# A change to a kernel

A Trainium2 kernel in raw Bass. Each change is traced through the code before it is run; then its result is given, and at the end why.

## The inputs

From the reference program:

~~~python
kernel_name = 'mk_vit_tower_cls_d1_tok_img2048_r4_5ffa75'
~~~

The reference program's inputs, by name, type and shape:

~~~text
x: float32 [8, 256, 64, 2]
cls_tok: float32 [1, 1, 512]
L0_tok_log_dt: float32 [256]
L0_tok_B_ri: float32 [256, 64, 2]
L0_tok_inv_A_real: float32 [256, 64]
L0_tok_A_imag: float32 [256, 64]
L0_attn_c_attn_w: float32 [576, 512]
L0_attn_c_attn_b: float32 [576]
L0_attn_c_proj_w: float32 [512, 512]
L0_attn_c_proj_b: float32 [512]
L0_ffn_router_w: float32 [32, 512]
L0_ffn_expert_bias: float32 [32]
L0_ffn_gate_w: float32 [32, 256, 512]
L0_ffn_up_w: float32 [32, 256, 512]
L0_ffn_down_w: float32 [32, 512, 256]
L0_ffn_shared_gate_w: float32 [256, 512]
L0_ffn_shared_up_w: float32 [256, 512]
L0_ffn_shared_down_w: float32 [512, 256]
~~~

## The kernel

This version passes the check below. Parts that the changes do not touch are left out, as marked.

~~~python
from contextlib import ExitStack
import numpy as np
import concourse.bass as bass
from concourse import mybir
NCH = 8
SEQ = 512
DM = 512
HD = 32
EPS = 1e-5
NEXP = 32
FF = 256
ALPHA = 7.0
NT = 17
TOKENS = 128 * (NT - 1) + NCH
SLOTS = TOKENS * 4 // 128 + NEXP
NS = SLOTS + 5
# ... lines 17 to 26 left out
    done(V.scalar_tensor_tensor(out=t, in0=k, scalar=-LN2_HI, in1=t, op0=ALU.mult, op1=ALU.add))
    done(V.scalar_tensor_tensor(out=t, in0=k, scalar=-LN2_LO, in1=t, op0=ALU.mult, op1=ALU.add))
# ... lines 29 to 35 left out
        done(V.scalar_tensor_tensor(out=k, in0=k, scalar=1 / fact[n], in1=t, op0=ALU.add, op1=ALU.mult))
    done(V.scalar_tensor_tensor(out=out, in0=k, scalar=1.0, in1=scale.bitcast(mybir.dt.float32), op0=ALU.add, op1=ALU.mult))
def ssm_stage(nc, T, H, preload):
# ... lines 39 to 48 left out
    with ExitStack() as ctx:
        sb = lambda name, shape, dt=f32: ctx.enter_context(nc.sbuf_tensor(name, shape, dt))
        sem = lambda name: ctx.enter_context(nc.semaphore(name))
# ... lines 52 to 124 left out
            def done(ins):
                steps[0] += 1
                ins.then_inc(dve_step, 1)
                dve.wait_ge(dve_step, steps[0])
# ... lines 129 to 214 left out
def attention_inputs(nc, ctx, T, H):
# ... lines 216 to 222 left out
    tiles = {n: ctx.enter_context(nc.sbuf_tensor("at_" + n, s, mybir.dt.float32)) for n, s in shapes.items()}
    loads = [(t[:], T[n].partition_broadcast(128) if n == "bo" else T[n]) for n, t in tiles.items()]
    return tuple(tiles.values()), loads + [(H[:, NT - 1, :], T["cls"].partition_broadcast(128))]
def attention_stage(nc, T, H, inputs):
    f32, bf16, fr = mybir.dt.float32, mybir.dt.bfloat16, mybir.dt.float32r
    ALU, ACT, AX = mybir.AluOpType, mybir.ActivationFunctionType, mybir.AxisListType
    KC = DM // 128
    NB = 4
    STEPS = 2 * NB
    ITERS = NCH // NB
    GROUPS = 4 * STEPS
    NK = 1 + 2 * 128
    CLS = 2 * NCH
    SCALE = float(HD) ** -0.5
# ... lines 237 to 259 left out
    with ExitStack() as ctx:
        sb = lambda name, shape, dt=f32: ctx.enter_context(nc.sbuf_tensor("at_" + name, shape, dt))
        pb = lambda name, shape, dt=f32: ctx.enter_context(nc.psum_tensor("at_" + name, shape, dt))
        sem = lambda name: ctx.enter_context(nc.semaphore("at_" + name))
        watt, wo, bias, bo, ident, maskf, selh, selv, quad = inputs
# ... lines 265 to 268 left out
        mv = sb("mv", [128, 2, 2])
        ve = sb("ve", [128, 2])
        rstd = sb("rstd", [128, 2])
# ... lines 272 to 280 left out
        xT = sb("xT", [128, KC, 128])
# ... lines 282 to 300 left out
        xn_ready = sem("xn_ready")
# ... lines 302 to 317 left out
        with nc.Block() as block:
            @block.tensor
            def _(pe):
# ... lines 321 to 337 left out
                with pe.Fori(0, ITERS) as it:
                    def project_in(b):
                        for p in range(2):
                            bank, uses = transposed(it, ("x", b, p))
                            pe.wait_ge(xn_ready, it * (2 * NB) + 2 * b + p + 2)
                            pe.wait_ge(tp_free[bank], uses)
# ... lines 344 to 346 left out
                            last.then_inc(tp_full[bank], 1)
                        for p in range(2):
                            bank, uses = transposed(it, ("x", b, p))
                            pe.wait_ge(tp_free[bank], uses + 1)
# ... lines 351 to 360 left out
                        bank, uses = transposed(it, ("v", b, 0))
                        pe.wait_ge(qk_free, it * QK_USES + QK[("qkv", b, 5)] + 3)
                        pe.wait_ge(tp_free[bank], uses)
# ... lines 364 to 366 left out
                        last.then_inc(tp_full[bank], 1)
                    def scores(n, j):
                        b, p, g = n // 2, n % 2, 4 * n + j
                        for m in range(4):
                            pe.wait_ge(exp_done, it * (4 * GROUPS) + 4 * g + m + 1)
# ... lines 372 to 382 left out
                            nc.tensor.matmul(S[m][:, keys - 128:keys], identb[:], maskb[:], start=False, stop=True,
                                             skip_group_check=True).then_inc(sc_full, 1)
                    def transpose_probs(g):
                        n, j = divmod(g, 4)
                        pe.wait_ge(exp_done, it * (4 * GROUPS) + 4 * g + 8)
                        for kc in range(1 + n % 2):
                            bank, uses = transposed(it, ("p", g, kc))
                            pe.wait_ge(tp_free[bank], uses)
# ... lines 391 to 393 left out
                            last.then_inc(tp_full[bank], 1)
                        pe.wait_ge(tp_full[bank], uses)
                        pe.sem_inc(pg_read, 1)
                    def context(n):
                        b, p = n // 2, n % 2
                        bank, uses = transposed(it, ("r", n, 0))
                        pe.wait_ge(rec_ready, it * STEPS + n + 1)
                        pe.wait_ge(p0_done, it * GROUPS + 4 * n + 6)
                        pe.wait_ge(tp_free[bank], uses)
                        pe.sem_inc(turn, 1)
                        nc.tensor.transpose(tp[bank][:, 0:128], r2[:, n % 2, :], ident[:]).then_inc(tp_full[bank], 1)
# ... lines 405 to 414 left out
                        pe.wait_ge(tp_free[bank], uses + 1)
# ... lines 416 to 449 left out
            def _(act):
                A = nc.scalar
                A.copy(wh[:], watt[:]).then_inc(wh_ready, 1)
                A.copy(oh[:], wo[:]).then_inc(wh_ready, 1)
                act.wait_ge(cls_step, 1)
                A.copy(xT[:], tp[0][:].rearrange("p (k t) -> p k t", k=KC)).then_inc(act_step, 1)
# ... lines 456 to 463 left out
                A.activation(kT[:, 1, 0:1], qk[:, 0:1], ACT.Identity, bias=bias[:, 4:5]).then_inc(act_step, 1)
                A.activation(v0[:], qk[:, 128:256], ACT.Identity, bias=bias[:, 5:6]).then_inc(act_step, 1)
# ... lines 466 to 468 left out
                with act.Fori(0, ITERS) as it:
                    def evacuate(use, dst, view):
                        bank, uses = transposed(it, use)
                        if bank == 0:
                            act.wait_ge(tp_full[0], uses)
                            A.copy(dst, view(tp[0])).then_inc(tp_free[0], 1)
                    def project_in(b):
                        for p in range(2):
                            bank, uses = transposed(it, ("x", b, p))
                            act.wait_ge(tp_full[bank], uses)
                            A.copy(xh[:, :, 128 * p:128 * p + 128],
                                   tp[bank][:].rearrange("p (k t) -> p k t", k=KC)).then_inc(xh_ready, 1)
                        for m in range(6):
# ... lines 482 to 489 left out
                            if m < 4:
                                A.activation(qT[:, b % 2, m, :], src, ACT.Identity, bias=bias[:, m:m + 1],
                                             scale=SCALE).then_inc(qk_free, 1)
                            else:
                                dst = kT[:, b % 2, 1:NK] if m == 4 else vT[:]
                                A.activation(dst, src, ACT.Identity, bias=bias[:, m:m + 1]).then_inc(qk_free, 1)
                        evacuate(("v", b, 0), vtok[:, b % 2], lambda t: t[:, 0:256].rearrange("p (k d) -> p k d", k=2)[:, :, 0:HD])
                    def probs(n, j):
                        g = 4 * n + j
                        act.wait_ge(pg_read, it * GROUPS + g + 1)
                        act.wait_ge(p0_done, it * GROUPS + g + 1)
                        for m in range(4):
                            keys = 129 if n % 2 == 0 else NK
                            act.wait_ge(max_done, it * (4 * GROUPS) + 4 * g + m + 1)
# ... lines 504 to 513 left out
                    def context(n):
# ... lines 515 to 517 left out
                        A.copy(rb[:], qk[:]).then_inc(qk_free, 1)
                    def split_context(n):
                        act.wait_ge(ctx_ready, it * STEPS + n + 2)
                        A.copy(ch[:], ctxT[:]).then_inc(ch_ready, 1)
# ... lines 522 to 536 left out
            def _(dve):
# ... lines 538 to 544 left out
                def moments(tiles, count):
# ... lines 546 to 549 left out
                    for q in range(len(tiles)):
                        V.bn_aggr(mv[:, q, :], st6[:, q, :]).then_inc(aggr, 1)
                    dve.wait_ge(aggr, count)
                    dve.sem_inc(dve_turn, 1)
                    V.tensor_scalar(ve[:, 0:len(tiles)], mv[:, 0:len(tiles), 1], 1.0, EPS, ALU.mult, ALU.add).then_inc(var_ready, 1)
                def normalize(q, h):
                    V.tensor_scalar(xn[:, q, :], h, mv[:, q, 0:1], rstd[:, q:q + 1], ALU.subtract, ALU.mult).then_inc(xn_ready, 1)
# ... lines 557 to 560 left out
                V.tensor_tensor(wl[:], watt[:], wh[:].bitcast(f32), ALU.subtract).then_inc(wl_ready, 1)
# ... lines 562 to 565 left out
                V.tensor_tensor(H[:, CLS, :], H[:, CLS, :], bo[:], ALU.add).then_inc(dve_step, 1)
                dve.wait_ge(dve_step, 3)
                V.tensor_tensor(H[:, CLS, :], H[:, CLS, :], qk[:], ALU.add).then_inc(dve_step, 1)
# ... lines 569 to 572 left out
                with dve.Fori(0, ITERS) as it:
                    def evacuate(use, dst, view):
                        bank, uses = transposed(it, use)
# ... lines 576 to 580 left out
                    def batch_moments(b):
                        k = it * (2 * NB) + 2 * b
                        dve.wait_ge(xn_ready, k + 1)
                        dve.sem_inc(dve_turn, 1)
                        moments([tile(b, 0), tile(b, 1)], k + 3)
                    def rows(b):
                        k = it * (2 * NB) + 2 * b
                        dve.wait_ge(rstd_ready, it * NB + b + 2)
                        for p in range(2):
                            if b == 0:
                                dve.wait_ge(cls_step, 1)
                            else:
                                bank, uses = transposed(it, ("x", b - 1, p))
                                dve.wait_ge(tp_full[bank], uses)
                            dve.sem_inc(dve_turn, 1)
                            normalize(p, tile(b, p))
                    def first_column(g):
# ... lines 598 to 600 left out
                        dve.wait_ge(exp_done, it * (4 * GROUPS) + 4 * g + 8)
# ... lines 602 to 604 left out
                    def project_in(b):
                        for p in range(2):
                            bank, uses = transposed(it, ("x", b, p))
                            dve.wait_ge(xh_ready, it * (2 * NB) + 2 * b + p + 1)
                            part = xh[:, :, 128 * p:128 * p + 128]
                            V.tensor_tensor(xl[:, :, 128 * p:128 * p + 128],
                                            tp[bank][:].rearrange("p (k t) -> p k t", k=KC), part.bitcast(f32),
                                            ALU.subtract).then_inc(tp_free[bank], 1)
                        evacuate(("v", b, 0), vtok[:, b % 2], lambda t: t[:, 0:256].rearrange("p (k d) -> p k d", k=2)[:, :, 0:HD])
                    def maxima(n, j):
                        g = 4 * n + j
                        for m in range(4):
                            keys = 129 if n % 2 == 0 else NK
                            dve.wait_ge(sc_full, it * (4 * GROUPS) + 4 * g + m + 1)
                            dve.wait_ge(exp_done, it * (4 * GROUPS) + 4 * g + m + 1)
# ... lines 620 to 627 left out
                    def reciprocals(n):
                        dve.wait_ge(exp_done, it * (4 * GROUPS) + 16 * n + 16 + 4)
# ... lines 630 to 635 left out
                    def split_context(n):
                        dve.wait_ge(ch_ready, it * STEPS + n + 1)
                        dve.sem_inc(dve_turn, 1)
                        V.tensor_tensor(cl[:], ctxT[:], ch[:].bitcast(f32), ALU.subtract).then_inc(ctx_split, 1)
# ... lines 640 to 674 left out
            def _(pool):
                P = nc.gpsimd
# ... lines 677 to 680 left out
                P.tensor_scalar(bias[:, 0:4], bias[:, 0:4], SCALE, None, ALU.mult).then_inc(pool_step, 2)
# ... lines 682 to 684 left out
                P.tensor_tensor(ol[:], wo[:], oh[:].bitcast(f32), ALU.subtract).then_inc(wl_ready, 1)
# ... lines 686 to 689 left out
                with pool.Fori(0, ITERS) as it:
                    def rows(b):
                        for p in range(2):
                            k = it * (2 * NB) + 2 * b + p
                            pool.wait_ge(xn_ready, k + 2)
                            pool.sem_inc(pool_turn, 1)
                            h = H[:, bass.ds(k, 1), :].rearrange("q o d -> q (o d)")
                            P.tensor_tensor(h, h, bo[:], ALU.add).then_inc(hb_ready, 1)
                    def split_keys(b):
                        pool.wait_ge(qk_free, it * QK_USES + QK[("qkv", b, 5)] + 3)
                        pool.sem_inc(pool_turn, 1)
                        P.tensor_copy(qh[:, b % 2], qT[:, b % 2, :, 128:256]).then_inc(high_ready, 1)
                        P.tensor_copy(kp[:, 0], kT[:, b % 2]).then_inc(high_ready, 1)
                        pool.wait_ge(high_ready, it * (3 * NB) + 3 * b + 2)
                        pool.sem_inc(pool_turn, 1)
                        P.tensor_tensor(ql[:, b % 2], qT[:, b % 2, :, 128:256], qh[:, b % 2].bitcast(f32), ALU.subtract)
                        P.tensor_tensor(kp[:, 1], kT[:, b % 2], kp[:, 0].bitcast(f32), ALU.subtract).then_inc(high_ready, 1)
                        pool.wait_ge(high_ready, it * (3 * NB) + 3 * b + 3)
                        pool.sem_inc(pool_turn, 1)
                        for part, k_ in enumerate((kh, kl)):
                            P.tensor_tensor(k_[:, b % 2], kp[:, part].bitcast(f32).unsqueeze(1).to_broadcast([128, 4, NK + 1]),
                                            quad[:].unsqueeze(2).to_broadcast([128, 4, NK + 1]), ALU.mult).then_inc(keys_ready, 1)
# ... lines 712 to 715 left out
                        split_keys(b)
def route_stage(nc, T, H, slot_info, slot_rows):
    f32, bf16, i32, u32 = mybir.dt.float32, mybir.dt.bfloat16, mybir.dt.int32, mybir.dt.uint32
    ALU, ACT, AX = mybir.AluOpType, mybir.ActivationFunctionType, mybir.AxisListType
    KC = DM // 128
# ... lines 721 to 728 stand in the diff
        sb = lambda name, shape, dt=f32: ctx.enter_context(nc.sbuf_tensor("rt_" + name, shape, dt))
        sem = lambda name: ctx.enter_context(nc.semaphore("rt_" + name))
        ident = sb("ident", [128, 128])
        upf = sb("upf", [128, 128])
        upper = sb("upper", [128, 128], bf16)
        onesb = sb("onesb", [128, 128], bf16)
        iota = sb("iota", [128, 128])
        rowid = sb("rowid", [128, 1])
        isrow = sb("isrow", [128, 1])
        rw = sb("rw", [128, KC, NE])
        eb = sb("eb", [128, NE])
        sgu = sb("sgu", [128, KC, 2 * FF])
        sdn = sb("sdn", [128, FC, DM])
        mhalf = sb("mhalf", [128, 1])
        zero = sb("zero", [128, DM + NE])
        st6 = sb("st6", [128, NT, 6])
        mv = sb("mv", [128, NT, 2])
        ve = sb("ve", [128, NT])
        rstd = sb("rstd", [128, NT])
# ... lines 748 to 754 stand in the diff
        top = sb("top", [128, NT, 8])
        topi = sb("topi", [128, NT, 8], u32)
        topf = sb("topf", [128, NT, 8])
        pick = sb("pick", [128, NT, 4, NE], bf16)
        mask = sb("mask", [128, NT, NE], bf16)
        tsum = sb("tsum", [128, NT, 1])
        cnt = sb("cnt", [128, 6, NE])
        cnti = sb("cnti", [128, NE], i32)
# ... lines 763 to 782 stand in the diff
        tab, rowp = bank[6], bank[7]
        in_ready, w_ready, zero_done, x2_done, acc_done = (sem(n) for n in ("in_ready", "w_ready", "zero_done", "x2_done", "acc_done"))
# ... lines 785 to 791 stand in the diff
        gu_full, gu_taken, gate_ready, silu_ready, act_ready = (sem(n) for n in ("gu_full", "gu_taken", "gate_ready", "silu_ready", "act_ready"))
        y_full, y_taken, down_done = sem("y_full"), sem("y_taken"), sem("down_done")
        info_ready, row_full, rank_read = sem("info_ready"), sem("row_full"), sem("rank_read")
        with nc.Block() as block:
            @block.sync
            def _(sp):
                for dst, name in ((ident[:], "ident"), (upf[:], "upper"), (iota[:], "iota"), (rowid[:], "rowid"), (isrow[:], "isrow")):
                    sp.dma_start(dst, T[name]).then_inc(in_ready, 16)
                sp.dma_start(rw[:], T["router"]).then_inc(in_ready, 16)
# ... lines 801 to 805 left out
                sp.dma_start(T["acc"][TOKENS:TOKENS + 128, :], zero[:, 0:DM]).then_inc(zero_done, 16)
                sp.wait_ge(probs_ready, 1)
                for t in range(NT):
                    n = 128 if t < CLS else TOKENS - 128 * CLS
                    sp.dma_start(T["x2"][128 * t:128 * t + n, :], xa[0:n, t, :]).then_inc(x2_done, 16)
                for t in range(NT):
                    n = 128 if t < CLS else TOKENS - 128 * CLS
                    sp.wait_ge(y_taken, t + 1)
                    sp.dma_start(T["acc"][128 * t:128 * t + n, :], H[0:n, t, :]).then_inc(acc_done, 16)
                sp.wait_ge(zero_done, 32)
                sp.wait_ge(x2_done, 16 * NT)
                sp.wait_ge(acc_done, 16 * NT)
            @block.tensor
            def _(pe):
                M = nc.tensor.matmul
# ... lines 821 to 827 stand in the diff
                            last = nc.tensor.transpose(tx[t % 2][:, 128 * kc:128 * kc + 128],
                                                       xa[:, t, 128 * kc:128 * kc + 128], ident[:])
# ... lines 830 to 858 stand in the diff
                    n = 128 * len(tiles)
                    if q:
                        pe.wait_ge(gu_taken, q)
                    for m in range(2 * FC):
                        for kc in range(KC):
                            last = M(gu[m][:, 0:n], sgu[:, kc, 128 * m:128 * m + 128],
                                     xT[:, kc, 128 * tiles[0]:128 * tiles[0] + n], start=(kc == 0), stop=(kc == KC - 1))
                    last.then_inc(gu_full, 1)
                def down(q):
                    pe.wait_ge(act_ready, q + 1)
                    for k, t in enumerate(GROUPS[q]):
                        if t >= 2:
                            pe.wait_ge(y_taken, t - 1)
                        for c in range(FC):
                            last = M(yb[t % 2][:], actT[q % 2][:, c, 128 * k:128 * k + 128], sdn[:, c, :],
                                     start=(c == 0), stop=(c == FC - 1))
                        last.then_inc(y_full, 1)
                    pe.wait_ge(y_full, GROUPS[q][-1] + 1)
# ... lines 877 to 888 stand in the diff
                gate_up(2)
                pe.wait_ge(mask_ready, 1)
                flat = mask[:].rearrange("p t e -> p (t e)")
                M(rank[0][:], upper[:], flat[:, 0:512], start=True, stop=False, skip_group_check=True)
                for d in range(1, NT - 1):
                    M(rank[0][:, NE * d:512], onesb[:], flat[:, 0:512 - NE * d], start=False, stop=(d == NT - 2),
                      skip_group_check=True)
                M(rank[1][:, 0:NE], upper[:], mask[:, NT - 1, :], start=True, stop=False, skip_group_check=True)
                for t in range(NT - 1):
                    M(rank[1][:, 0:NE], onesb[:], mask[:, t, :], start=False, stop=(t == NT - 2), skip_group_check=True)
                for t in range(NT):
                    last = M(rank[1][:, NE:2 * NE], onesb[:], mask[:, t, :], start=False, stop=(t == NT - 1),
                             skip_group_check=True)
                last.then_inc(rank_full, 1)
# ... lines 903 to 915 stand in the diff
                             skip_group_check=True)
                last.then_inc(row_full, 1)
# ... lines 918 to 946 stand in the diff
                steps = [0]
                def done(ins):
                    steps[0] += 1
                    ins.then_inc(dve_step, 1)
                    dve.wait_ge(dve_step, steps[0])
# ... lines 952 to 957 left out
                def moments(part):
                    for t in part:
                        V.bn_stats(st6[:, t, :], H[:, t, :]).then_inc(dve_step, 1)
                    steps[0] += len(part)
                    dve.wait_ge(dve_step, steps[0])
                    for t in part:
                        V.bn_aggr(mv[:, t, :], st6[:, t, :]).then_inc(dve_step, 1)
                    steps[0] += len(part)
                    dve.wait_ge(dve_step, steps[0])
# ... lines 967 to 976 stand in the diff
                    if k >= 1:
                        normalize(k - 1)
                dve.wait_ge(in_ready, 7 * 16)
                V.tensor_copy(upper[:], upf[:])
                def clipped(q):
                    n = 128 * len(GROUPS[q])
                    dve.wait_ge(gu_full, q + 1)
                    if q:
                        dve.wait_ge(silu_ready, q)
                    for c in range(FC):
                        last = V.tensor_scalar(gc[:, c, 0:n], gu[c][:, 0:n], -ALPHA, ALPHA, ALU.max, ALU.min)
                    last.then_inc(gate_ready, 1)
                    for c in range(FC):
                        last = V.tensor_scalar(uc[:, c, 0:n], gu[FC + c][:, 0:n], -ALPHA, ALPHA, ALU.max, ALU.min)
                    last.then_inc(gu_taken, 1)
                    dve.wait_ge(gu_taken, q + 1)
# ... lines 993 to 1013 stand in the diff
                exponential(V, done, e, e, s, p, scale)
                done(V.tensor_scalar(s, e, 2.0, None, ALU.add))
                done(V.reciprocal(s2, s))
                done(V.tensor_tensor(s, e, s2, ALU.mult))
# ... lines 1018 to 1031 left out
                done(V.tensor_tensor(w[0][:], score[:], eb[:].unsqueeze(1).to_broadcast([128, NT, NE]), ALU.add))
# ... lines 1033 to 1043 left out
                for k in range(4):
                    V.tensor_tensor(pick[:, :, k, :], iota[:, 0:NE].unsqueeze(1).to_broadcast([128, NT, NE]),
                                    topf[:, :, k:k + 1].to_broadcast([128, NT, NE]), ALU.is_equal).then_inc(dve_step, 1)
# ... lines 1047 to 1059 left out
                V.tensor_tensor(xa[:, :, DM:], w[1][:], tsum[:].to_broadcast([128, NT, NE]), ALU.mult).then_inc(probs_ready, 1)
# ... lines 1061 to 1063 left out
                done(V.tensor_copy(n_, rank[1][:, NE:2 * NE]))
# ... lines 1065 to 1068 left out
                for k in range(5):
                    d = 1 << k
                    V.tensor_copy(dst[:, 0:d], src[:, 0:d])
                    done(V.tensor_tensor(dst[:, d:], src[:, d:], src[:, :NE - d], ALU.add))
                    src, dst = dst, (tmp_ if dst is end_ else end_)
                end_ = src
                done(V.tensor_tensor(cnt[:, 4, :], end_, tiles_, ALU.subtract))
                done(V.tensor_scalar(cnt[:, 4, :], cnt[:, 4, :], 128.0, None, ALU.mult))
                V.tensor_tensor(w[0][:, 0:NT - 1, :], rank[0][:].rearrange("p (t e) -> p t e", e=NE),
                                cnt[:, 4, :].unsqueeze(1).to_broadcast([128, NT - 1, NE]), ALU.add)
                V.tensor_tensor(w[0][:, NT - 1, :], rank[1][:, 0:NE], cnt[:, 4, :], ALU.add).then_inc(rank_read, 1)
                dve.wait_ge(rank_read, 1)
# ... lines 1081 to 1089 left out
                V.tensor_copy(posf[:, 0].rearrange("p t k -> p (t k)"), pi(1))
                done(V.tensor_copy(posf[:, 1].rearrange("p t k -> p (t k)"), pi(2)))
                V.tensor_scalar(posf[:, 0, CLS, :], posf[:, 0, CLS, :], 1.0, isrow[:], ALU.add, ALU.mult).then_inc(dve_step, 1)
                steps[0] += 1
                dve.wait_ge(dve_step, steps[0])
                V.tensor_scalar(posf[:, 0, CLS, :], posf[:, 0, CLS, :], -1.0, None, ALU.add).then_inc(pos_ready, 1)
                dve.wait_ge(pos_ready, 1)
                V.tensor_scalar(info[:, 0, :], end_, rowid[:], None, ALU.is_le)
                done(V.tensor_scalar(info[:, 1, :], tiles_, 0.0, None, ALU.is_gt))
# ... lines 1099 to 1116 stand in the diff
                V.tensor_scalar(spare[:], rowid[:], float(TOKENS + 128), None, ALU.add).then_inc(dve_step, 1)
                steps[0] += 1
                dve.wait_ge(dve_step, steps[0])
                done(V.scalar_tensor_tensor(out=tabf[:, 2, :], in0=tabf[:, 0, :], scalar=spare[:], in1=tabf[:, 1, :],
                                            op0=ALU.mult, op1=ALU.add))
                done(V.tensor_copy(slot_rows[:], tabf[:, 2, :]))
                dve.wait_ge(row_full, 1)
                V.tensor_scalar(infor[:, 0, :], rowp[0:1, 0:128], float(NE - 1), None, ALU.min)
                done(V.tensor_scalar(infor[:, 3, :], rowp[0:1, 0:128], float(NE), None, ALU.is_lt))
# ... lines 1126 to 1139 left out
            def _(pool):
                P = nc.gpsimd
                pool.wait_ge(dve_step, 2)
                for k, part in enumerate(STATS):
                    r = slice(part[0], part[-1] + 1)
# ... lines 1145 to 1156 stand in the diff
    KC = DM // 128
    FC = FF // 128
    ITERS = SLOTS // UN
    WCOLS = KC * 2 * FF + FC * DM
    assert UN == WBUF and SLOTS % UN == 0
    with ExitStack() as ctx:
        sb = lambda name, shape, dt=f32: ctx.enter_context(nc.sbuf_tensor("ex_" + name, shape, dt))
        sem = lambda name: ctx.enter_context(nc.semaphore("ex_" + name))
        ident = sb("ident", [128, 128])
# ... lines 1166 to 1168 left out
        xg = [sb(f"xg{n}", [128, DM + NEXP]) for n in range(4)]
        share = sb("share", [128, 4])
        xT = [sb(f"xT{n}", [128, KC, 128]) for n in range(2)]
        gc = sb("gc", [128, FF])
        uc = sb("uc", [128, FF])
        sil = sb("sil", [128, FF])
        act_ = sb("act", [128, FF])
        actT = sb("actT", [128, FC, 128])
        ys = [sb(f"ys{n}", [128, DM]) for n in range(2)]
        pb = lambda name: ctx.enter_context(nc.psum_tensor("ex_" + name, [128, 512], f32))
        tx, ta = pb("tx"), pb("ta")
# ... lines 1180 to 1188 left out
        gu_full, gate_ready, gu_taken, silu_ready, act_ready = (sem(n) for n in ("gu_full", "gate_ready", "gu_taken", "silu_ready", "act_ready"))
# ... lines 1190 to 1196 left out
        with nc.Block() as block:
            @block.sync
            def _(sp):
                sp.dma_start(ident[:], T["ident"]).then_inc(ident_ready, 16)
# ... lines 1201 to 1220 left out
            def _(pe):
                M = nc.tensor.matmul
# ... lines 1223 to 1246 left out
                with pe.Fori(0, ITERS) as it:
                    with used(pe, it):
                        base = weights(it * UN)
                        for n in range(UN):
# ... lines 1251 to 1257 left out
                            pe.wait_ge(act_ready, s + 1)
# ... lines 1259 to 1272 left out
            def _(act):
                A = nc.scalar
# ... lines 1275 to 1277 left out
                with act.Fori(0, ITERS) as it:
                    with used(act, it):
                        for n in range(UN):
                            s = it * UN + n
                            act.wait_ge(gate_ready, s + 1)
                            A.activation(sil[:], gc[:], ACT.Silu).then_inc(silu_ready, 1)
                            act.wait_ge(ta_full, s + 1)
                            A.copy(actT[:].rearrange("p c t -> p (c t)"), ta[:, 0:FF]).then_inc(ta_taken, 1)
# ... lines 1286 to 1288 left out
                            A.activation(ys[n % 2][:], yb[n % 2][:], ACT.Copy, scale=share[:, n:n + 1]).then_inc(y_ready, 1)
            @block.vector
            def _(dve):
                V = nc.vector
                def take_rows(n, count):
                    dve.wait_ge(tx_full, count)
                    V.tensor_copy(xT[n % 2][:].rearrange("p k t -> p (k t)"), tx[:]).then_inc(tx_taken, 1)
# ... lines 1296 to 1299 left out
                with dve.Fori(0, ITERS) as it:
                    with used(dve, it):
                        for n in range(UN):
                            s = it * UN + n
                            dve.wait_ge(gu_full, s + 1)
                            V.tensor_scalar(gc[:], gu[n % 2][:, 0:FF], -ALPHA, ALPHA, ALU.max, ALU.min).then_inc(gate_ready, 1)
                            V.tensor_scalar(uc[:], gu[n % 2][:, FF:2 * FF], -ALPHA, ALPHA, ALU.max, ALU.min).then_inc(gu_taken, 1)
                            dve.wait_ge(gu_taken, s + 2)
                            dve.wait_ge(silu_ready, s + 1)
                            V.tensor_tensor(act_[:], sil[:], uc[:], ALU.mult).then_inc(act_ready, 1)
                            take_rows(n + 2, s + 3)
            @block.gpsimd
            def _(pool):
                P = nc.gpsimd
                def gather(slot, n, count):
                    P.tensor_copy(gidx[n % 4][:], slot_rows[:, bass.ds(slot, 1)]).then_inc(idx_ready, 1)
# ... lines 1316 to 1319 left out
                def take_share(slot, n):
                    expert = pool.value_load(slot_info[0:1, bass.ds(slot * 4, 1)], min_val=0, max_val=NEXP - 1)
                    P.tensor_copy(share[:, n % 4:n % 4 + 1], xg[n % 4][:, bass.ds(expert + DM, 1)]).then_inc(share_ready, 1)
                def take_rows_index(slot, n):
                    P.tensor_copy(sidx[n % 2][:], slot_rows[:, bass.ds(slot, 1)]).then_inc(sidx_ready, 1)
# ... lines 1325 to 1364 left out
def build(nc, T):
# ... lines 1366 to 1369 left out
    with ExitStack() as ctx:
        slot_info = ctx.enter_context(nc.sbuf_tensor("slot_info", [1, 4 * 128], i32))
        slot_rows = ctx.enter_context(nc.sbuf_tensor("slot_rows", [128, NS], u32))
        with nc.sbuf_tensor("H", [128, NT, DM], f32) as H:
# ... lines 1374 to 1430 left out
~~~

## The check

Each version is built for the chip and then run in the instruction-level simulator with its race detector on. The run must end, and the outputs must be finite and agree with the reference within bounds. A version can fail by a data race, a semaphore race, a deadlock, NaN or inf, wrong values, a read of memory that it has not written, or a refusal by the build. The simulator fills memory that was never written with NaN and refuses most reads of bytes that still belong to an earlier tile. The race detector takes semaphore waits and drains, with what follows from them, as order. Queue order serves between TensorE's matmuls and transposes, except in the row-tile case below; on another engine it does not order a compute instruction's write after an earlier compute instruction's read, whatever the distance. It also counts as data races, when nothing orders them, two engines on one PSUM bank and 32-partition quadrant, reads included; two matmuls from different row tiles of one tiling mode into one bank and quadrant; and two Pool instructions in which different Q7 cores both read or both write the same 16 partitions, the cores being counted from each operand's start partition. A wait on an engine's compute instruction covers its earlier compute instructions. Most reads of SBUF or PSUM bytes last written under another tensor's name are refused, padding included.

## Change 1, to the kernel above

~~~diff
--- before.py
+++ after.py
@@ -721,8 +721,9 @@
     FC = FF // 128
     CLS = NT - 1
     GROUPS = [list(range(t, min(t + 4, NT))) for t in range(0, NT, 4)]
-    STATS = [range(t, min(t + 6, NT)) for t in range(0, NT, 6)]
-    SB = 6
+    STATS = [range(0, 2)] + [range(t, t + 5) for t in range(2, NT, 5)]
+    SB = 12
+    HALF = 8
     TERMS = 8
     NE = NEXP
     with ExitStack() as ctx:
@@ -748,7 +749,6 @@
         spare = sb("spare", [128, 1])
         xa = sb("xa", [128, NT, DM + NE])
         xT = sb("xT", [128, KC, NT * 128])
-        lT = sb("lT", [NE, 512])
         L = sb("L", [128, NT, NE])
         w = [sb(f"w{k}", [128, NT, NE]) for k in range(4)]
         score = sb("score", [128, NT, NE])
@@ -763,20 +763,20 @@
         pos = sb("pos", [128, NT, 4])
         posi = sb("posi", [128, 3, NT * 4], i32)
         posf = sb("posf", [128, 2, NT, 4])
-        rowsel = sb("rowsel", [128, SB, 4, 128], bf16)
+        rowsel = sb("rowsel", [128, NT, 4, 128], bf16)
         slotsel = sb("slotsel", [128, SB, 4, 2, NS], bf16)
-        eqs = sb("eqs", [128, 4, NS])
+        eqs = sb("eqs", [128, 4, 4, NS], bf16)
+        nmr = sb("nmr", [128, NT])
         info = sb("info", [128, 3, NE])
         infoc = sb("infoc", [128, 2])
         infor = sb("infor", [1, 5, 128])
         infoi = sb("infoi", [1, 128], i32)
         tabf = sb("tabf", [128, 3, NS])
-        sil = sb("sil", [128, FC, 512])
         gc = sb("gc", [128, FC, 512])
         uc = sb("uc", [128, FC, 512])
         actT = [sb(f"actT{n}", [128, FC, 512]) for n in range(2)]
         bank = [ctx.enter_context(nc.psum_tensor(f"rt_p{k}", [128, 512], f32)) for k in range(8)]
-        tx, lg, lt = bank[0:2], bank[2], bank[3]
+        tx, lg = bank[0:2], bank[2:4]
         gu = bank[0:4]
         rank = bank[6:8]
         yb = bank[4:6]
@@ -785,7 +785,9 @@
         dve_step = sem("dve_step")
         var_ready, rstd_ready, xn_ready = sem("var_ready"), sem("rstd_ready"), sem("xn_ready")
         tx_full, tx_taken = sem("tx_full"), sem("tx_taken")
-        lg_full, lg_taken, lt_full, lt_taken = sem("lg_full"), sem("lg_taken"), sem("lt_full"), sem("lt_taken")
+        lg_full, lg_taken = sem("lg_full"), sem("lg_taken")
+        shift_ready, xa_ready, eq_ready, eq_read = sem("shift_ready"), sem("xa_ready"), sem("eq_ready"), sem("eq_read")
+        rowsel_late = sem("rowsel_late")
         sp_ready, root_ready = sem("sp_ready"), sem("root_ready")
         probs_ready, mask_ready, rank_full = sem("probs_ready"), sem("mask_ready"), sem("rank_full")
         pos_ready, rowsel_ready, slotsel_ready, table_used = sem("pos_ready"), sem("rowsel_ready"), sem("slotsel_ready"), sem("table_used")
@@ -821,7 +823,7 @@
                 pe.wait_ge(in_ready, 7 * 16)
                 def transpose_rows(q):
                     for t in GROUPS[q]:
-                        pe.wait_ge(xn_ready, t + 1)
+                        pe.wait_ge(xa_ready if t % 2 else xn_ready, t // 2 + 1)
                         if t >= 2:
                             pe.wait_ge(tx_taken, t - 1)
                         for kc in range(KC):
@@ -830,29 +832,20 @@
                         last.then_inc(tx_full, 1)
                 def logits(q):
                     tiles = GROUPS[q]
-                    n = 128 * len(tiles)
                     pe.wait_ge(tx_taken, tiles[-1] + 1)
-                    if q:
-                        pe.wait_ge(lg_taken, q)
-                    for kc in range(KC):
-                        last = M(lg[0:NE, 0:n], rw[:, kc, :], xT[:, kc, 128 * tiles[0]:128 * tiles[0] + n],
-                                 start=(kc == 0), stop=(kc == KC - 1))
+                    if q >= 2:
+                        pe.wait_ge(lg_taken, q - 1)
+                    for k, t in enumerate(tiles):
+                        for kc in range(KC):
+                            last = M(lg[q % 2][:, NE * k:NE * k + NE], xT[:, kc, 128 * t:128 * t + 128], rw[:, kc, :],
+                                     start=(kc == 0), stop=(kc == KC - 1), skip_group_check=True)
                     last.then_inc(lg_full, 1)
-                def transpose_logits(q):
-                    pe.wait_ge(lg_taken, q + 1)
-                    if q:
-                        pe.wait_ge(lt_taken, q)
-                    for k in range(len(GROUPS[q])):
-                        last = nc.tensor.transpose(lt[:, NE * k:NE * k + NE], lT[:, 128 * k:128 * k + 128], ident[0:NE, 0:NE])
-                    last.then_inc(lt_full, 1)
-                for q in range(len(GROUPS) + 2):
+                for q in range(len(GROUPS) + 1):
                     if q < len(GROUPS):
                         transpose_rows(q)
-                    if q >= 2:
-                        transpose_logits(q - 2)
-                    if 1 <= q <= len(GROUPS):
+                    if q >= 1:
                         logits(q - 1)
-                pe.wait_ge(lt_taken, len(GROUPS))
+                pe.wait_ge(lg_taken, len(GROUPS))
                 pe.wait_ge(w_ready, 32)
                 def gate_up(q):
                     tiles = GROUPS[q]
@@ -877,12 +870,15 @@
                     pe.sem_inc(down_done, 1)
                 def table(tiles):
                     for t in tiles:
-                        pe.wait_ge(rowsel_ready, t + 1)
+                        if t < HALF:
+                            pe.wait_ge(rowsel_ready, t + 1)
+                        else:
+                            pe.wait_ge(rowsel_late, t + 1 - HALF)
                         pe.wait_ge(slotsel_ready, t + 1)
                         for k in range(4):
-                            last = M(tab[:, 0:2 * NS], rowsel[:, t % SB, k, :], slotsel[:, t % SB, k].rearrange("p a s -> p (a s)"),
+                            last = M(tab[:, 0:2 * NS], rowsel[:, t, k, :], slotsel[:, t % SB, k].rearrange("p a s -> p (a s)"),
                                      start=(t == 0 and k == 0), stop=(t == NT - 1 and k == 3))
-                        last.then_inc(table_used, 1)
+                    last.then_inc(table_used, 1)
                 gate_up(0)
                 gate_up(1)
                 down(0)
@@ -903,13 +899,12 @@
                 down(1)
                 gate_up(3)
                 down(2)
-                pe.wait_ge(rank_read, 1)
-                table(range(0, SB))
                 gate_up(4)
                 down(3)
-                table(range(SB, 2 * SB))
+                pe.wait_ge(rank_read, 1)
+                table(range(0, HALF))
                 down(4)
-                table(range(2 * SB, NT))
+                table(range(HALF, NT))
                 pe.wait_ge(info_ready, 1)
                 for k in range(2):
                     last = M(rowp[0:1, 128 * k:128 * k + 128], infoc[:, k:k + 1], ident[:], start=(k == 0), stop=True,
@@ -918,29 +913,49 @@
             @block.scalar
             def _(act):
                 A = nc.scalar
-                for q in range(len(GROUPS) + 2):
+                def normalize(t):
+                    k = [p for p, part in enumerate(STATS) if t in part][0]
+                    act.wait_ge(shift_ready, k + 1)
+                    A.activation(xa[:, t, 0:DM], H[:, t, :], ACT.Identity, bias=nmr[:, t:t + 1],
+                                 scale=rstd[:, t:t + 1]).then_inc(xa_ready, 1)
+                normalize(1)
+                for q in range(len(GROUPS) + 1):
                     if q < len(GROUPS):
                         for t in GROUPS[q]:
+                            if t % 2 == 0 and t + 3 < NT:
+                                normalize(t + 3)
                             act.wait_ge(tx_full, t + 1)
                             A.copy(xT[:, :, 128 * t:128 * t + 128],
                                    tx[t % 2][:].rearrange("p (k t) -> p k t", k=KC)).then_inc(tx_taken, 1)
-                    if q >= 2:
-                        tiles = GROUPS[q - 2]
-                        act.wait_ge(lt_full, q - 1)
+                    if q >= 1:
+                        tiles = GROUPS[q - 1]
+                        act.wait_ge(lg_full, q)
                         A.copy(L[:, tiles[0]:tiles[-1] + 1, :].rearrange("p t e -> p (t e)"),
-                               lt[:, 0:NE * len(tiles)]).then_inc(lt_taken, 1)
-                    if 1 <= q <= len(GROUPS):
-                        n = 128 * len(GROUPS[q - 1])
-                        act.wait_ge(lg_full, q)
-                        A.copy(lT[:, 0:n], lg[0:NE, 0:n]).then_inc(lg_taken, 1)
+                               lg[(q - 1) % 2][:, 0:NE * len(tiles)]).then_inc(lg_taken, 1)
+                def select_slots(g):
+                    tiles = GROUPS[g]
+                    act.wait_ge(eq_ready, g + 1)
+                    if tiles[0] >= SB:
+                        act.wait_ge(table_used, 1)
+                    t0 = tiles[0] % SB
+                    A.activation(slotsel[:, t0:t0 + len(tiles), :, 0, :], eqs[:, 0:len(tiles)], ACT.Copy,
+                                 scale=rowid[:]).then_inc(eq_read, 1)
+                    for k, t in enumerate(tiles):
+                        A.activation(slotsel[:, t % SB, :, 1, :], eqs[:, k], ACT.Copy, scale=float(t + 1)).then_inc(slotsel_ready, 1)
+                    act.wait_ge(eq_read, g + 1)
                 for q, tiles in enumerate(GROUPS):
                     n = 128 * len(tiles)
                     act.wait_ge(gate_ready, q + 1)
-                    A.activation(sil[:, :, 0:n], gc[:, :, 0:n], ACT.Silu).then_inc(silu_ready, 1)
+                    A.activation(gc[:, :, 0:n], gc[:, :, 0:n], ACT.Silu).then_inc(silu_ready, 1)
                     if q == 0:
                         act.wait_ge(sp_ready, 1)
                         A.activation(score[:].rearrange("p t e -> p (t e)"), w[2][:].rearrange("p t e -> p (t e)"),
                                      ACT.Sqrt).then_inc(root_ready, 1)
+                    if q == 3:
+                        for g in range(3):
+                            select_slots(g)
+                for g in range(3, len(GROUPS)):
+                    select_slots(g)
             @block.vector
             def _(dve):
                 V = nc.vector
@@ -967,10 +982,15 @@
                     V.tensor_scalar(ve[:, part[0]:part[-1] + 1], mv[:, part[0]:part[-1] + 1, 1], 1.0, EPS,
                                     ALU.mult, ALU.add).then_inc(var_ready, 1)
                 def normalize(k):
+                    part = STATS[k]
+                    r = slice(part[0], part[-1] + 1)
                     dve.wait_ge(rstd_ready, k + 1)
-                    for t in STATS[k]:
-                        V.tensor_scalar(xa[:, t, 0:DM], H[:, t, :], mv[:, t, 0:1], rstd[:, t:t + 1],
-                                        ALU.subtract, ALU.mult).then_inc(xn_ready, 1)
+                    V.scalar_tensor_tensor(out=nmr[:, r], in0=mv[:, r, 0], scalar=-1.0, in1=rstd[:, r],
+                                           op0=ALU.mult, op1=ALU.mult).then_inc(shift_ready, 1)
+                    for t in part:
+                        if t % 2 == 0:
+                            V.tensor_scalar(xa[:, t, 0:DM], H[:, t, :], mv[:, t, 0:1], rstd[:, t:t + 1],
+                                            ALU.subtract, ALU.mult).then_inc(xn_ready, 1)
                 for k in range(len(STATS) + 1):
                     if k < len(STATS):
                         moments(STATS[k])
@@ -993,21 +1013,24 @@
                     dve.wait_ge(silu_ready, q + 1)
                     if q >= 2:
                         dve.wait_ge(down_done, q - 1)
-                    V.tensor_tensor(actT[q % 2][:, :, 0:n], sil[:, :, 0:n], uc[:, :, 0:n], ALU.mult).then_inc(act_ready, 1)
+                    V.tensor_tensor(actT[q % 2][:, :, 0:n], gc[:, :, 0:n], uc[:, :, 0:n], ALU.mult).then_inc(act_ready, 1)
                 def add_shared(q, half):
                     for t in GROUPS[q][2 * half:2 * half + 2]:
                         dve.wait_ge(y_full, t + 1)
                         V.tensor_tensor(H[:, t, :], H[:, t, :], yb[t % 2][:], ALU.add).then_inc(y_taken, 1)
-                def select_slots(tiles):
-                    for t in tiles:
-                        if t >= SB:
-                            dve.wait_ge(table_used, t - SB + 1)
-                        done(V.tensor_tensor(eqs[:], iota[:, 0:NS].unsqueeze(1).to_broadcast([128, 4, NS]),
-                                             posf[:, 0, t, :].unsqueeze(2).to_broadcast([128, 4, NS]), ALU.is_equal))
-                        done(V.tensor_scalar(slotsel[:, t % SB, :, 0, :], eqs[:], rowid[:], None, ALU.mult))
-                        V.tensor_scalar(slotsel[:, t % SB, :, 1, :], eqs[:], float(t + 1), None, ALU.mult).then_inc(slotsel_ready, 1)
-                        dve.wait_ge(slotsel_ready, t + 1)
-                dve.wait_ge(lt_taken, len(GROUPS))
+                def match_slots(g):
+                    tiles = GROUPS[g]
+                    r, n = slice(tiles[0], tiles[-1] + 1), len(tiles)
+                    if g:
+                        dve.wait_ge(slotsel_ready, GROUPS[g - 1][-1] + 1)
+                        dve.wait_ge(eq_read, g)
+                    V.tensor_tensor(eqs[:, 0:n], iota[:, 0:NS].unsqueeze(1).unsqueeze(1).to_broadcast([128, n, 4, NS]),
+                                    posf[:, 0, r, :].unsqueeze(3).to_broadcast([128, n, 4, NS]), ALU.is_equal).then_inc(eq_ready, 1)
+                def match_rows(tiles):
+                    r, n = slice(tiles[0], tiles[-1] + 1), len(tiles)
+                    V.tensor_tensor(rowsel[:, r], iota[:].unsqueeze(1).unsqueeze(1).to_broadcast([128, n, 4, 128]),
+                                    posf[:, 1, r, :].unsqueeze(3).to_broadcast([128, n, 4, 128]), ALU.is_equal).then_inc(rowsel_ready, n)
+                dve.wait_ge(lg_taken, len(GROUPS))
                 e, s, s2, p = (flat(x) for x in w)
                 scale = flat(w[2]).bitcast(i32)
                 done(V.scalar_tensor_tensor(out=e, in0=flat(L), scalar=-1.0, in1=flat(L), op0=ALU.mult, op1=ALU.min))
@@ -1099,18 +1122,21 @@
                 done(V.tensor_tensor(info[:, 2, :], info[:, 0, :], info[:, 1, :], ALU.mult))
                 V.tensor_reduce(out=infoc[:, 0:1], in_=info[:, 0, :], axis=AX.X, op=ALU.add)
                 V.tensor_reduce(out=infoc[:, 1:2], in_=info[:, 2, :], axis=AX.X, op=ALU.add).then_inc(info_ready, 1)
+                match_slots(0)
+                match_rows(GROUPS[0])
+                match_slots(1)
+                match_rows(GROUPS[1])
                 clipped(3)
                 add_shared(2, 0)
-                select_slots(range(0, SB))
                 add_shared(2, 1)
+                match_slots(2)
                 clipped(4)
                 add_shared(3, 0)
-                select_slots(range(SB, 2 * SB))
                 add_shared(3, 1)
-                select_slots(range(2 * SB, 2 * SB + 3))
+                match_slots(3)
+                match_slots(4)
                 add_shared(4, 0)
-                select_slots(range(2 * SB + 3, NT))
-                dve.wait_ge(table_used, NT)
+                dve.wait_ge(table_used, 2)
                 V.tensor_scalar(tabf[:, 0, :], tab[:, NS:2 * NS], 0.0, None, ALU.is_equal)
                 done(V.tensor_scalar(tabf[:, 1, :], tab[:, NS:2 * NS], 128.0, -128.0, ALU.mult, ALU.add))
                 done(V.tensor_tensor(tabf[:, 1, :], tabf[:, 1, :], tab[:, 0:NS], ALU.add))
@@ -1145,12 +1171,10 @@
                     pool.wait_ge(var_ready, k + 1)
                     P.tensor_tensor(rstd[:, r], ve[:, r], mhalf[:].to_broadcast([128, len(part)]), ALU.pow).then_inc(rstd_ready, 1)
                 pool.wait_ge(pos_ready, 1)
-                for t in range(NT):
-                    if t >= SB:
-                        pool.wait_ge(table_used, t - SB + 1)
+                for t in range(HALF, NT):
                     for k in range(4):
-                        last = P.tensor_scalar(rowsel[:, t % SB, k, :], iota[:], posf[:, 1, t, k:k + 1], None, ALU.is_equal)
-                    last.then_inc(rowsel_ready, 1)
+                        last = P.tensor_scalar(rowsel[:, t, k, :], iota[:], posf[:, 1, t, k:k + 1], None, ALU.is_equal)
+                    last.then_inc(rowsel_late, 1)
 def expert_stage(nc, T, slot_info, slot_rows):
     f32, i32 = mybir.dt.float32, mybir.dt.uint32
     ALU, ACT = mybir.AluOpType, mybir.ActivationFunctionType
~~~

### Trace

**Step 1. Hunks in order.**
- Constants: STATS becomes 0-1, 2-6, 7-11, 12-16; SB goes from 6 to 12; HALF = 8.
- SBUF: `lT` and `sil` go; `rowsel` grows to NT tiles, `slotsel` to 12, `eqs` becomes bf16 [4, 4, NS]; `nmr` is new.
- PSUM: `tx` is banks 0-1, `lg` is banks 2-3, `lt` goes.
- Semaphores: `lt_full` and `lt_taken` go; `shift_ready`, `xa_ready`, `eq_ready`, `eq_read`, `rowsel_late` come.
- PE: `transpose_rows` waits by parity; `logits` writes tokens on partitions; `transpose_logits` goes; `table` is called as 0-7 and 8-16, with one increment per call.
- ACT: normalizes odd tiles, copies `lg` into `L`, runs Silu in place on `gc`, and gets `select_slots`.
- DVE: `nmr`, even tiles, the product from `gc`, `match_slots`, `match_rows`, a new call order.
- Pool: `rowsel` for tiles 8-16 only.

**Step 2. Space.** `rowsel` is 17·4·128·2 = 17408 (was 6144), `slotsel` 12·4·2·101·2 = 19392 (was 9696), `eqs` 3232 (was 1616), `nmr` 68. Removed: `lT` 2048, `sil` 4096. Does the stage still fit?

The printed total in bytes:
- H, slot_info, slot_rows: 37268.
- `ident` to `rstd`: 17844, giving 55112.
- `spare`, `xa`, `xT`: 71812, giving 126924.
- `L`, `w`, `score`: 13056, giving 139980.
- `top` to `cnti`: 8036, giving 148016.
- `pos`, `posi`, `posf`: 1632, giving 149648.
- `rowsel`, `slotsel`, `eqs`, `nmr`: 40100, giving 189748.
- `info` to `tabf`: 4676, giving 194424.
- `gc`, `uc`, `actT`: 16384, giving 210808.

If small tensors are rounded up to 32 bytes, about 330 more are needed: about 211140. The Trainium skill's SBUF page puts the usable space near 208 KiB, which is 212992. The printed tensors fit with little to spare. Allocations in the left-out part of `build` cannot be counted.

**Step 3. Normalization.** Odd tiles need `nmr` and `rstd`. DVE waits `rstd_ready` k+1, writes `nmr[:, r]` and increments `shift_ready`; ACT waits `shift_ready` k+1. The Pool write of `rstd` reaches ACT through that chain. ACT computes rstd·H − mean·rstd, the same value up to rounding.

Counts: t=1 waits `xa_ready` 1, t=3 waits 2, t=15 waits 8. ACT normalizes 1, then 3 at t=0, 5 at t=2, and 15 at t=12; at t=14 the test `t + 3 < NT` is false. Even tiles reach `xn_ready` 9 at t=16. DVE waits on nothing from ACT here, so no cycle arises through DVE. The x2 DMA reads odd tiles after `probs_ready`. DVE had by then waited `lg_taken` 5, which covers ACT's earlier writes.

**Step 4. Logits.** Could the repeated `start=(kc == 0)` in one bank spoil a neighbour? The groups are issued one after another, each finished before the next start. The Trainium skill's PSUM page says that first_mm clears bits and not data, so finished columns stay. Bank use: q=2 rewrites `lg[0]` after `lg_taken` 1; q=4 rewrites it after 3. ACT reads the other bank meanwhile. `gate_up(0)` takes banks 0-3 after `lg_taken` 5. This holds.

**Step 5. `gc` in place.** The product now reads `gc`, and the next `clipped` writes it on the same engine. What orders that write after the read? `uc` has the same reader and is rewritten with no wait between it and the `gc` write, so both need the same order. The DVE calls between `clipped(3)` and `clipped(4)` changed and now hold no `done`.

One path left is this: `down(2)` at t=10 waits `y_taken` 9. That is the add of tile 8, in `add_shared(2, 0)`, after the product of q=3. PE then increments `y_full` to 11, and `add_shared(2, 1)` waits 11. The product is covered before `clipped(4)` writes.

**Step 6. The slot chain by hand.** DVE order is now `match_slots(0)`, `match_rows(GROUPS[0])`, `match_slots(1)`, `match_rows(GROUPS[1])`, `clipped(3)`.
- `match_slots(0)`: g=0 has no wait; it writes `eqs` and brings `eq_ready` to 1.
- `match_rows(GROUPS[0])` brings `rowsel_ready` to 4.
- `match_slots(1)`: `dve.wait_ge(slotsel_ready, GROUPS[g - 1][-1] + 1)` is a wait for 4, then `dve.wait_ge(eq_read, g)` for 1.

Who raises `slotsel_ready` to 4? Only ACT's `select_slots(0)`: four activations, k=0..3. Where does ACT call it? Inside the Silu loop, under `if q == 3:`, after `act.wait_ge(gate_ready, q + 1)`, a wait for 4, and after the Silu of q=3.

**Step 7. Who raises `gate_ready` to 4?** `clipped(q)` increments it once, by `last.then_inc(gate_ready, 1)`, and takes q in order. The calls for q=0, 1, 2 stand in left-out lines; the fourth increment is the printed `clipped(3)`. It comes after `match_slots(1)` in the DVE stream, and DVE stands at that wait. An earlier fourth increment cannot be hidden: `clipped(3)` itself is the fourth group's.

So DVE waits for `slotsel_ready` 4 with `gate_ready` at 3, and ACT waits for `gate_ready` 4 before it can make the first `slotsel_ready`. `eq_read` 1 comes from the same `select_slots(0)` and is stuck too. No third engine increments either semaphore. The cycle does not depend on timing.

**Step 8. The other engines.** PE passes `gate_up(3)`, which needs `gu_taken` 3. In `down(2)`, t=10 needs `y_taken` 9 from `add_shared(2, 0)`, which DVE never reaches, so PE stops as well. Pool finishes `rowsel` for tiles 8-16 after `pos_ready`. SP waits on `y_taken`. Nothing frees DVE.

**Step 9. Remaining places.** `match_slots(2)` sits before `clipped(4)`, and ACT's `select_slots(2)` belongs to q=3, so that pairing would run. `table_used` 1 is needed by `select_slots(3)`; `table(range(0, HALF))` needs `slotsel_ready` 8, made earlier. Group 3 then writes slots 0-3 while the later table call reads 8-11 and 0-4, and the first call has finished with slots 0-7. `rowsel` is written by DVE for 0-7 and by Pool for 8-16, with separate semaphores. These are sound, but most of them lie behind the cycle.

**Step 10. Weighing.** Space is tight but the printed sum fits. Normalization, logits and the `gc` reuse are ordered. The cycle between `match_slots(1)` on DVE and the `gate_ready` 4 wait on ACT is certain on every schedule and comes before any output is complete. The forecast is a deadlock in the routing stage.

Verdict before the run: it deadlocks (chance of passing: 3 in 100).

### Result

The version deadlocked.

~~~text
DeadlockException: Deadlock detected!
simulate(): machine quiescent with 27 timeline(s) still parked — deadlock:
  core 0 I-5893: parked on SemWait { wait: SyncWait { sync_type: semaphore, id: 179, ant_name: Some("rt_y_taken"), wait_mode: sem_ge_imm, wait_value: Some(9), wait_reg: None }, receive_overhead_ns: 0 }
  core 0 I-6248: parked on SemWait { wait: SyncWait { sync_type: semaphore, id: 179, ant_name: Some("rt_y_taken"), wait_mode: sem_ge_imm, wait_value: Some(9), wait_reg: None }, receive_overhead_ns: 29 }
  core 0 I-6470: parked on SemWait { wait: SyncWait { sync_type: semaphore, id: 175, ant_name: Some("rt_gate_ready"), wait_mode: sem_ge_imm, wait_value: Some(4), wait_reg: None }, receive_overhead_ns: 8 }
[cut]
~~~

## Trying a fix

Steps 6 and 7 found it: `rt_gate_ready` 4 is ACT's wait before `select_slots(0)`. The two `rt_y_taken` 9 waits fit PE and SP, step 8. DVE's line is in the cut. Group 0 must be selected before that wait; groups 1 and 2 may stay.

~~~diff
--- before.py
+++ after.py
@@ -952,6 +952,8 @@
                         A.activation(score[:].rearrange("p t e -> p (t e)"), w[2][:].rearrange("p t e -> p (t e)"),
                                      ACT.Sqrt).then_inc(root_ready, 1)
+                    if q == 2:
+                        select_slots(0)
                     if q == 3:
-                        for g in range(3):
+                        for g in range(1, 3):
                             select_slots(g)
                 for g in range(3, len(GROUPS)):
~~~

After Silu 2, ACT waits `eq_ready` 1, which needs no fourth gate, then raises `slotsel_ready` to 4 and `eq_read` to 1. DVE passes `match_slots(1)` and reaches `clipped(3)`. Groups 1 and 2 are selected before gate 5, and `match_slots(2)` precedes `clipped(4)`. Counts and space are unchanged. The remaining risk is a race in left-out lines, likely around `gc`, or a fault that the deadlock hid. Chance of passing: 82 in 100.

The patched version passed the check.

The run confirms that the deadlock is gone and that the version passes the check in the simulator; it was not run on a chip. The patch cures the fault, adds no semaphore or wait, and takes nothing of the change back. "Group 0 must be selected before that wait" holds only while the DVE order stays: calling `clipped(3)` before `match_slots(1)` would also break the cycle, which no run tried. The printed part of the message does not show DVE's wait: that DVE stands at `slotsel_ready` 4 follows from the code, and the patched run agrees with it.

## Why change 1 failed

The deciding rule comes from the code: each of the two engines waits for an increment that stands behind the other's wait. The hang guide of the Trainium skill lists unsatisfiable semaphore waits as a cause of hangs, so a chip would hang too (not run).

Before the change `select_slots` ran wholly on DVE, after `clipped(3)`, and ACT took no part in it.

The trace in hindsight. Steps 6 and 7 decided it, and they hold. Step 8 holds for PE and SP.

Step 2's sum of 210808 bytes recounts; that the program was built and simulated settles the doubt about space. Step 7 placed the calls for q=0, 1, 2 in left-out lines, yet the printed `clipped(3)` is enough. The patched version also supports the ordering closed in steps 3 to 5 and 9, for the simulator only; no run tested those hunks alone.

To carry over. When a step of one engine's stream is moved to another engine, write both streams side by side and check, for each wait on either engine, that its increment does not stand, directly or through other engines, behind a wait that needs an instruction issued after the first wait on the same engine. Here that meant placing each `select_slots` against the `gate_ready` wait and each `match_slots` against `clipped`.
